# A change to a kernel

A Trainium2 kernel in Tile for eight cores. Each change is traced through the code before it is run; then its result is given, and at the end why.

## The inputs

From the reference program:

~~~python
kernel_name = 'mk_xattn_ffn_d1_seqx_r4_4d04ca'
~~~

The reference program's inputs, by name, type and shape, before any split over the cores:

~~~text
x: bfloat16 [8, 512, 256]
ctx_1024: bfloat16 [8, 512, 256]
L0_xattn_wq_w: bfloat16 [256, 256]
L0_xattn_wq_b: bfloat16 [256]
L0_xattn_wk_w: bfloat16 [256, 256]
L0_xattn_wk_b: bfloat16 [256]
L0_xattn_wv_w: bfloat16 [256, 256]
L0_xattn_wv_b: bfloat16 [256]
L0_xattn_wo_w: bfloat16 [256, 256]
L0_xattn_wo_b: bfloat16 [256]
L0_ffn_router_w: bfloat16 [8, 256]
L0_ffn_w1: bfloat16 [8, 256, 1024]
L0_ffn_w2: bfloat16 [8, 1024, 256]
~~~

## The kernel

This version passes the check below.

~~~python
import concourse.tile as tile
import concourse.bass as bass
from concourse import libnrt, mybir
F32 = mybir.dt.float32
BF = mybir.dt.bfloat16
I32 = mybir.dt.int32
U32 = mybir.dt.uint32
I16 = mybir.dt.int16
AF = mybir.ActivationFunctionType
ALU = mybir.AluOpType
AX = mybir.AxisListType
PA = libnrt.PhysicalAddress
ALL8 = ("core_a", "core_b", "hbm")
def input_shard_spec():
    return {"x": (ALL8, None, None), "ctx_1024": (ALL8, None, None)}
def kernel(tc, ins, outs):
    nc = tc.nc
    out = outs[0]
    x_d = ins["x"]
    c_d = ins["ctx_1024"]
    with (
        tc.sbuf_pool(name="const", bufs=1) as cp,
        tc.sbuf_pool(name="work", bufs=1) as wp,
        tc.psum_pool(name="ps", bufs=1) as ps,
    ):
        E = mybir.EngineType
        x_sb = cp.tile([128, 4, 256], BF, name="x_sb")
        c_sb = cp.tile([128, 4, 256], BF, name="c_sb")
        wsb = {nm: cp.tile([128, 2, 256], BF, name=nm + "_sb") for nm in ("wk", "wq", "wv", "wo")}
        def load_x(eng, dst, src, i):
            eng.dma_start(out=dst[:, 2 * i:2 * i + 2, :],
                          in_=src[0, i * 256:(i + 1) * 256, :].rearrange("(p a) d -> p a d", p=128))
        def load_w(eng, nm):
            eng.dma_start(out=wsb[nm][:], in_=ins[f"L0_xattn_{nm}_w"].rearrange("(a p) d -> p a d", p=128))
        load_x(nc.sync, x_sb, x_d, 0)
        load_x(nc.scalar, c_sb, c_d, 0)
        load_w(nc.sync, "wk")
        load_x(nc.scalar, c_sb, c_d, 1)
        load_w(nc.sync, "wq")
        nc.scalar.preload_act_table_set("natural_log_exp_and_others")
        ones = cp.tile([128, 128], BF, name="ones")
        nc.vector.memset(ones[:], 1.0)
        zeros = cp.tile([128, 512], BF, name="zeros")
        nc.vector.memset(zeros[:], 0.0)
        ident = cp.tile([128, 128], BF, name="ident")
        nc.gpsimd.affine_select(out=ident[:], in_=ones[:], pattern=[[-1, 128]], compare_op=ALU.is_equal,
                                fill=0.0, base=0, channel_multiplier=1)
        brow = cp.tile([1, 2, 256], BF, name="brow")
        bvo = cp.tile([128, 2, 256], BF, name="bvo")
        for i, nm in ((1, "wk"), (0, "wq")):
            nc.gpsimd.dma_start(out=brow[:, i, :], in_=ins[f"L0_xattn_{nm}_b"][None, :])
        load_x(nc.sync, x_sb, x_d, 1)
        load_w(nc.sync, "wv")
        load_w(nc.sync, "wo")
        for i, nm in ((2, "wv"), (3, "wo")):
            nc.sync.dma_start(out=bvo[:, i - 2, :], in_=ins[f"L0_xattn_{nm}_b"][None, :].broadcast_to([128, 256]))
        r_sb = cp.tile([8, 256], BF, name="r_sb")
        nc.sync.dma_start(out=r_sb[:], in_=ins["L0_ffn_router_w"][:, :])
        w1_sb = cp.tile([128, 8, 2, 1024], BF, name="w1_sb")
        w2_sb = cp.tile([128, 8, 8, 256], BF, name="w2_sb")
        def load_experts():
            for e in range(8):
                nc.sync.dma_start(out=w1_sb[:, e], in_=ins["L0_ffn_w1"][e].rearrange("(c p) h -> p c h", p=128))
                nc.sync.dma_start(out=w2_sb[:, e], in_=ins["L0_ffn_w2"][e].rearrange("(m p) d -> p m d", p=128))
        hm0 = cp.tile([128, 8], F32, name="hm0")
        hmask = cp.tile([128, 8], F32, name="hmask")
        nc.gpsimd.affine_select(out=hm0[:], in_=ones[:, 0:8], pattern=[[-16, 8]], compare_op=ALU.is_ge,
                                fill=0.0, base=0, channel_multiplier=1)
        nc.gpsimd.affine_select(out=hmask[:], in_=hm0[:], pattern=[[16, 8]], compare_op=ALU.is_ge,
                                fill=0.0, base=15, channel_multiplier=-1)
        epst = cp.tile([128, 1], F32, name="epst")
        nc.vector.memset(epst[:], 1e-5)
        v_aug = cp.tile([128, 4, 16, 17], BF, name="v_aug")
        nc.gpsimd.memset(v_aug[:, :, :, 16:17], 1.0)
        mone = cp.tile([128, 2], F32, name="mone")
        nc.gpsimd.memset(mone[:], -1.0)
        euler = cp.tile([128, 8], F32, name="euler")
        nc.gpsimd.memset(euler[:], 2.718281828459045)
        gatew = cp.tile([128, 8], F32, name="gatew")
        nc.gpsimd.memset(gatew[:, 0:2], 1.0)
        nc.gpsimd.memset(gatew[:, 2:8], 1e-9)
        mhalf = cp.tile([128, 2], F32, name="mhalf")
        nc.gpsimd.memset(mhalf[:], -0.5)
        triu = cp.tile([128, 128], BF, name="triu")
        nc.gpsimd.affine_select(out=triu[:], in_=ones[:], pattern=[[1, 128]], compare_op=ALU.is_gt,
                                fill=0.0, base=0, channel_multiplier=-1)
        iota0 = cp.tile([128, 512], I16, name="iota0")
        nc.gpsimd.iota(iota0[:], [[1, 512]], base=0, channel_multiplier=0, allow_small_or_imprecise_dtypes=True)
        iota8 = cp.tile([128, 8], F32, name="iota8")
        nc.gpsimd.iota(iota8[:], [[1, 8]], base=0, channel_multiplier=0, allow_small_or_imprecise_dtypes=True)
        ys = [cp.tile([128, 2, 256], BF, name=f"ys{i}") for i in range(4)]
        xsall = [cp.tile([128, 2, 768], BF, name=f"xsall{i}") for i in range(2)]
        for i in range(4):
            nc.gpsimd.memset(ys[i][:], 0.0)
        for i in range(2):
            nc.gpsimd.memset(xsall[i][:, :, 512:768], 0.0)
        def bank(shape, dt, name):
            return ps.tile(shape, dt, name=name, tag="b", bufs=3)
        def big(shape, dt, name):
            return ps.tile(shape, dt, name=name, tag="sc", bufs=2)
        def ln_stats(src):
            st = wp.tile([128, 2, 6], F32, name="st", bufs=2)
            mv = wp.tile([128, 2, 2], F32, name="mv", bufs=2)
            for a in range(2):
                nc.vector.bn_stats(out=st[:, a, :], in_=src[a])
            for a in range(2):
                nc.vector.bn_aggr(out=mv[:, a, :], in_=st[:, a, :])
            return mv
        def ln_rstd(mv, on_act, rs=None):
            if rs is None:
                rs = wp.tile([128, 2], F32, name="rs0", bufs=2)
            if on_act:
                nc.scalar.activation(rs[:], mv[:, :, 1], AF.Ln, bias=epst[:])
                nc.scalar.activation(rs[:], rs[:], AF.Exp, scale=-0.5)
            else:
                nc.vector.tensor_scalar(out=rs[:], in0=mv[:, :, 1], scalar1=1e-5, scalar2=None, op0=ALU.add)
                nc.gpsimd.tensor_tensor(out=rs[:], in0=rs[:], in1=mhalf[:], op=ALU.pow)
            return rs
        def ln_apply(src, mv, rs):
            xn = wp.tile([128, 2, 256], BF, name="xn", bufs=3)
            for a in range(2):
                nc.vector.tensor_scalar(out=xn[:, a, :], in0=src[a], scalar1=mv[:, a, 0:1], scalar2=rs[:, a:a + 1],
                                        op0=ALU.subtract, op1=ALU.mult)
            return xn
        def transpose_pair(src):
            p = bank([128, 2, 256], BF, "tpp")
            transpose_into(p, src)
            return p
        def transpose_into(p, src):
            for a in range(2):
                for c in range(2):
                    nc.tensor.transpose(p[:, c, a * 128:(a + 1) * 128], src[:, a, c * 128:(c + 1) * 128], ident[:])
        wT = {}
        def transpose_weight(nm, on_act=False):
            p = transpose_pair(wsb[nm])
            wT[nm] = cp.tile([128, 2, 256], BF, name=nm + "T")
            if on_act:
                nc.scalar.copy(wT[nm][:], p[:])
            else:
                nc.vector.tensor_copy(wT[nm][:], p[:])
        cT = cp.tile([128, 2, 512], BF, name="cT")
        kT = cp.tile([128, 2, 512], BF, name="kT")
        kz = cp.tile([128, 16, 512], BF, name="kz")
        xnT = cp.tile([128, 2, 512], BF, name="xnT")
        qT = cp.tile([128, 2, 512], BF, name="qT")
        bcol = cp.tile([128, 4], F32, name="bcol")
        rT = cp.tile([128, 2, 8], BF, name="rT")
        res = cp.tile([128, 4, 256], BF, name="res")
        def make_c(i, on_act):
            p = transpose_pair(c_sb[:, 2 * i:2 * i + 2, :])
            if on_act:
                nc.scalar.copy(cT[:, :, i * 256:(i + 1) * 256], p[:])
            else:
                nc.vector.tensor_copy(cT[:, :, i * 256:(i + 1) * 256], p[:])
        def make_bcol():
            bcp = bank([128, 4], F32, "bcp")
            for i in range(2):
                for c in range(2):
                    nc.tensor.matmul(bcp[:, 2 * i + c:2 * i + c + 1], lhsT=brow[0:1, i, c * 128:(c + 1) * 128],
                                     rhs=ones[0:1, 0:1], start=True, stop=True)
            nc.vector.tensor_copy(bcol[:], bcp[:])
        def make_k(G, on_act):
            kp = bank([128, 512], F32, "kp")
            for c in range(2):
                nc.tensor.matmul(kp[:], lhsT=wT["wk"][:, c, G * 128:(G + 1) * 128], rhs=cT[:, c, :],
                                 start=c == 0, stop=c == 1)
            if on_act:
                nc.scalar.activation(kT[:, G, :], kp[:], AF.Identity, bias=bcol[:, 2 + G:3 + G])
            else:
                nc.vector.tensor_scalar(out=kT[:, G, :], in0=kp[:], scalar1=bcol[:, 2 + G:3 + G], scalar2=None,
                                        op0=ALU.add)
        def make_kz(h):
            nc.vector.tensor_scalar(out=kz[:, h, :], in0=kT[:, h // 8, :], scalar1=hmask[:, h % 8:h % 8 + 1],
                                    scalar2=None, op0=ALU.mult)
        def q_proj(hf, Gs, on_act=False):
            for G in Gs:
                qp = bank([128, 256], F32, "qp")
                for c in range(2):
                    nc.tensor.matmul(qp[:], lhsT=wT["wq"][:, c, G * 128:(G + 1) * 128],
                                     rhs=xnT[:, c, hf * 256:(hf + 1) * 256], start=c == 0, stop=c == 1)
                if on_act:
                    nc.scalar.activation(qT[:, G, hf * 256:(hf + 1) * 256], qp[:], AF.Identity, bias=bcol[:, G:G + 1])
                else:
                    nc.vector.tensor_scalar(out=qT[:, G, hf * 256:(hf + 1) * 256], in0=qp[:],
                                            scalar1=bcol[:, G:G + 1], scalar2=None, op0=ALU.add)
        def x_src(hf):
            return [x_sb[:, 2 * hf + a, :] for a in range(2)]
        def xn_transposed(hf, xn):
            p = transpose_pair(xn)
            nc.vector.tensor_copy(xnT[:, :, hf * 256:(hf + 1) * 256], p[:])
        def make_v(a2):
            vp = bank([128, 2, 256], F32, "vp")
            for a in range(2):
                s0 = (2 * a2 + a) * 128
                for c in range(2):
                    nc.tensor.matmul(vp[:, a, :], lhsT=cT[:, c, s0:s0 + 128], rhs=wT["wv"][:, c, :],
                                     start=c == 0, stop=c == 1)
            for a in range(2):
                nc.vector.tensor_tensor(out=v_aug[:, 2 * a2 + a, :, 0:16],
                                        in0=vp[:, a, :].rearrange("p (h d) -> p h d", h=16),
                                        in1=bvo[:, 0, :].rearrange("p (h d) -> p h d", h=16), op=ALU.add)
        def make_rT():
            rTp = bank([128, 2, 8], BF, "rTp")
            for c in range(2):
                nc.tensor.transpose(rTp[:, c, :], r_sb[:, c * 128:(c + 1) * 128], ident[0:8, 0:8])
            nc.vector.tensor_copy(rT[:], rTp[:])
        scs, pts, avs, ats, rds = {}, {}, {}, {}, {}
        def qk(u):
            hf, h = divmod(u, 16)
            sc = big([128, 4, 256], F32, "sc")
            for st in range(4):
                nc.tensor.matmul(sc[:, st, :], lhsT=kz[:, h, st * 128:(st + 1) * 128],
                                 rhs=qT[:, h // 8, hf * 256:(hf + 1) * 256], start=True, stop=True)
            scs[u] = sc
        def ex(u):
            pt = wp.tile([128, 4, 256], BF, name="pt", bufs=5)
            nc.scalar.activation(pt[:], scs.pop(u)[:], AF.Exp, scale=0.25)
            pts[u] = pt
        def av(u):
            hf, h = divmod(u, 16)
            G, j = divmod(h, 8)
            if j == 0:
                avs[hf, G] = ps.tile([128, 2, 8, 17], F32, name="av", bufs=1)
                if G == 0:
                    ats[hf] = wp.tile([128, 2, 256], BF, name="at", bufs=2)
                    rds[hf] = wp.tile([128, 2, 2, 8, 1], F32, name="rd", bufs=2)
            o = avs[hf, G]
            pt = pts.pop(u)
            for a in range(2):
                for st in range(4):
                    nc.tensor.matmul(o[:, a, j, :], lhsT=pt[:, st, a * 128:(a + 1) * 128],
                                     rhs=v_aug[:, st, h, :], start=st == 0, stop=st == 3)
            if j == 7:
                rd = rds[hf][:, G]
                nc.vector.reciprocal(rd, o[:, :, :, 16:17])
                nc.vector.tensor_tensor(
                    out=ats[hf][:, :, G * 128:(G + 1) * 128].rearrange("p a (h d) -> p a h d", h=8),
                    in0=o[:, :, :, 0:16], in1=rd.broadcast_to([128, 2, 8, 16]), op=ALU.mult)
        bad = {}
        def keep_warm(b, n):
            for _ in range(n):
                nc.tensor.matmul(b[:], lhsT=zeros[:, 0:128], rhs=zeros[:], start=True, stop=True)
        def check_rows(hf, r):
            rd = rds[hf][:].rearrange("p g a h o -> p (g a h o)")
            cl = wp.tile([128, 32], F32, name="cl", bufs=2)
            ok = wp.tile([128, 32], BF, name="ok", bufs=2)
            nc.vector.tensor_scalar(out=cl[:], in0=rd, scalar1=1e-30, scalar2=1e25, op0=ALU.max, op1=ALU.min)
            okc = wp.tile([128, 1], BF, name="okc", bufs=2)
            nc.vector.scalar_tensor_tensor(out=ok[:], in0=cl[:], scalar=1.0, in1=rd, op0=ALU.mult, op1=ALU.is_equal,
                                           accum_out=okc[:])
            yield
            cnt = bank([128, 512], F32, "cnt")
            keep_warm(cnt, 2 * hf)
            nc.tensor.matmul(cnt[:, 0:1], lhsT=ones[:], rhs=okc[:], start=True, stop=True)
            toti = wp.tile([1, 1], I32, name="toti", bufs=2)
            nc.vector.tensor_scalar(out=toti[:], in0=cnt[0:1, 0:1], scalar1=-1.0, scalar2=4096.0, op0=ALU.mult, op1=ALU.add)
            yield
            bad[hf] = nc.values_load(toti[0:1, 0:1], min_val=0, max_val=4096,
                                     skip_runtime_bounds_check_because="a count of 4096 zeros and ones")
            if hf:
                keep_warm(bank([128, 512], F32, "idle"), 2)
            yield
            with tc.If(bad[hf] != 0, label=f"guard{hf}"):
                one = ps.tile([128, 512], F32, name="av", bufs=1) if hf else bank([128, 512], F32, "one")
                safe_attention(hf, one)
                redo = project(hf, r, one)
                if hf:
                    step(redo)
                else:
                    drain(redo)
            yield
        def safe_attention(hf, sc):
            tp = sc[:].bitcast(BF)[:, 0:512].rearrange("p (s t) -> p s t", s=4)
            with tc.For_i(0, 8) as j:
                for G in range(2):
                    for a in range(2):
                        nc.tensor.matmul(sc[:], lhsT=qT[:, G, hf * 256 + a * 128:hf * 256 + (a + 1) * 128],
                                         rhs=kz[:, bass.ds(j + 8 * G, 1), :].rearrange("p o s -> p (o s)"),
                                         start=True, stop=True)
                        mx = wp.tile([128, 1], F32, name="gmx")
                        nc.vector.reduce_max(out=mx[:], in_=sc[:], axis=AX.X)
                        sh = wp.tile([128, 512], F32, name="gsh")
                        nc.vector.tensor_scalar(out=sh[:], in0=sc[:], scalar1=mx[:], scalar2=0.25,
                                                op0=ALU.subtract, op1=ALU.mult)
                        prt = wp.tile([128, 2, 512], BF, name="gpr")
                        pr = prt[:, 0, :]
                        nc.gpsimd.tensor_tensor(out=pr, in0=euler[:, 0:1].broadcast_to([128, 512]), in1=sh[:],
                                                op=ALU.pow)
                        for st in range(4):
                            nc.tensor.transpose(tp[:, st, :], pr[:, st * 128:(st + 1) * 128], ident[:])
                        pt = prt[:, 1, :].rearrange("p (s t) -> p s t", s=4)
                        nc.vector.tensor_copy(pt, tp)
                        for st in range(4):
                            nc.tensor.matmul(sc[:, 0:17], lhsT=pt[:, st, :],
                                             rhs=v_aug[:, st, bass.ds(j + 8 * G, 1), :].rearrange("p o d -> p (o d)"),
                                             start=st == 0, stop=st == 3)
                        rd = wp.tile([128, 1], F32, name="grd")
                        nc.vector.reciprocal(rd[:], sc[:, 16:17])
                        nc.vector.tensor_scalar(out=ats[hf][:, a, bass.ds(j * 16 + G * 128, 16)], in0=sc[:, 0:16],
                                                scalar1=rd[:], scalar2=None, op0=ALU.mult)
        def project(hf, r, one=None):
            if "x2" not in r:
                r.update(aT=wp.tile([128, 2, 256], BF, name="aT", bufs=2),
                         x2=wp.tile([128, 2, 256], F32, name="x2", bufs=2),
                         st=wp.tile([128, 2, 6], F32, name="st", bufs=2),
                         mv=wp.tile([128, 2, 2], F32, name="mv", bufs=2),
                         rs=wp.tile([128, 2], F32, name="rs", bufs=2))
            aT, x2, st, mv, rs = (r[k] for k in ("aT", "x2", "st", "mv", "rs"))
            for a in range(2 if one is None or hf == 0 else 0):
                nc.gpsimd.tensor_tensor(out=x2[:, a, :], in0=x_sb[:, 2 * hf + a, :], in1=bvo[:, 1, :], op=ALU.add)
            if one is None:
                p = transpose_pair(ats[hf])
                nc.vector.tensor_copy(aT[:], p[:])
            else:
                p = one[:].bitcast(BF)[:, 0:512].rearrange("p (c t) -> p c t", c=2)
                transpose_into(p, ats[hf])
                nc.vector.tensor_copy(aT[:], p)
            yield
            if one is None:
                op = [bank([128, 256], F32, "op")[:] for _ in range(2)]
            else:
                op = [one[:, a * 256:(a + 1) * 256] for a in range(2)]
            for a in range(2):
                for G in range(2):
                    nc.tensor.matmul(op[a], lhsT=aT[:, G, a * 128:(a + 1) * 128], rhs=wT["wo"][:, G, :],
                                     start=G == 0, stop=G == 1)
                nc.vector.tensor_tensor(out=x2[:, a, :], in0=op[a], in1=x2[:, a, :], op=ALU.add)
                if hf == 0 or a:
                    for b in range(a if hf == 0 else 0, 2 if a else 1):
                        nc.vector.bn_stats(out=st[:, b, :], in_=x2[:, b, :])
                if a:
                    for b in range(2):
                        nc.vector.bn_aggr(out=mv[:, b, :], in_=st[:, b, :])
                    ln_rstd(mv, False, rs)
                yield
        def chain(hf, r):
            yield from project(hf, r)
            mv, rs = r["mv"], r["rs"]
            src = [r["x2"][:, a, :] for a in range(2)]
            xn = ln_apply(src, mv, rs)
            yield
            p2 = transpose_pair(xn)
            xT = wp.tile([128, 2, 256], BF, name="xT", bufs=2)
            nc.vector.tensor_copy(xT[:], p2[:])
            yield
            lp = bank([128, 2, 8], F32, "lp")
            for a in range(2):
                for c in range(2):
                    nc.tensor.matmul(lp[:, a, :], lhsT=xT[:, c, a * 128:(a + 1) * 128], rhs=rT[:, c, :],
                                     start=c == 0, stop=c == 1)
            top = wp.tile([128, 2, 8], F32, name="top", bufs=2)
            idx = wp.tile([128, 2, 8, 1], U32, name="idx", bufs=2)
            for a in range(2):
                nc.vector.max(out=top[:, a, :], in_=lp[:, a, :])
            for a in range(2):
                nc.vector.max_index(out=idx[:, a, :, 0], in_max=top[:, a, :], in_values=lp[:, a, :])
            cmp = wp.tile([128, 2, 2, 2, 8], F32, name="cmp", bufs=2)
            for q, o in ((0, ALU.is_equal), (1, ALU.is_gt)):
                nc.vector.tensor_tensor(out=cmp[:, q], in0=iota8[:, None, None, :].broadcast_to([128, 2, 2, 8]),
                                        in1=idx[:, :, 0:2, :].broadcast_to([128, 2, 2, 8]), op=o)
            mk = wp.tile([128, 2, 2, 8], BF, name="mk", bufs=2)
            cv = cmp[:].rearrange("p q a k e -> p (q a) k e")
            nc.vector.tensor_tensor(out=mk[:].rearrange("p q a e -> p (q a) e"), in0=cv[:, :, 0, :], in1=cv[:, :, 1, :],
                                    op=ALU.add)
            dl = wp.tile([128, 2, 8], F32, name="dl", bufs=2)
            nc.vector.tensor_tensor(out=dl[:], in0=top[:], in1=top[:, :, 0:1].broadcast_to([128, 2, 8]), op=ALU.subtract)
            yield
            pp = bank([128, 4, 1, 8], F32, "pp")
            for i, terms in enumerate((
                ((triu, 0, 0), (ones, 1, 0), (ones, 1, 1)),
                ((ones, 0, 0), (triu, 0, 1), (ones, 1, 0), (ones, 1, 1)),
                ((ones, 0, 0), (ones, 0, 1)),
                ((ones, 1, 0), (ones, 1, 1)),
            )):
                for j, (w, q, a) in enumerate(terms):
                    nc.tensor.matmul(pp[:, i, 0, :], lhsT=w[:], rhs=mk[:, q, a, :], start=j == 0,
                                     stop=j == len(terms) - 1)
            gk = wp.tile([128, 2, 2, 8], F32, name="gk", bufs=2)
            nc.vector.tensor_tensor(out=gk[:], in0=cmp[:, 0], in1=pp[:, 0:2].broadcast_to([128, 2, 2, 8]), op=ALU.mult)
            ni = wp.tile([1, 8], I32, name="ni", bufs=2)
            nc.vector.tensor_scalar(out=ni[:], in0=pp[0:1, 2, 0, :], scalar1=1.0, scalar2=256.0, op0=ALU.max, op1=ALU.min)
            gp = wp.tile([128, 4], F32, name="gp", bufs=2)
            nc.vector.reduce_sum(out=gp[:], in_=gk[:].rearrange("p a k e -> p (a k) e"), axis=AX.X)
            ofi = wp.tile([1, 8], I32, name="ofi", bufs=2)
            nc.vector.tensor_scalar(out=ofi[:], in0=pp[0:1, 3, 0, :], scalar1=512.0, scalar2=None, op0=ALU.min)
            r.update(ni=ni, ofi=ofi, gp=gp, dl=dl)
            d0 = wp.tile([128, 2, 512], BF, name="d0", bufs=2)
            dis = wp.tile([128, 2, 512], BF, name="dis", bufs=2)
            r.update(d0=d0, dis=dis)
            for a in range(2):
                nc.vector.tensor_scalar(out=d0[:, a, :], in0=iota0[:], scalar1=gp[:, 2 * a:2 * a + 1], scalar2=None,
                                        op0=ALU.is_equal)
                nc.vector.tensor_scalar(out=dis[:, a, :], in0=iota0[:], scalar1=gp[:, 2 * a + 1:2 * a + 2],
                                        scalar2=None, op0=ALU.is_equal)
                nc.vector.tensor_tensor(out=dis[:, a, :], in0=dis[:, a, :], in1=d0[:, a, :], op=ALU.add)
                yield
            for c in range(2):
                xg = bank([128, 512], F32, "xg")
                for a in range(2):
                    nc.tensor.matmul(xg[:], lhsT=xn[:, a, c * 128:(c + 1) * 128], rhs=dis[:, a, :],
                                     start=a == 0, stop=a == 1)
                    if hf == 0 and a == 0:
                        yield
                if c and hf:
                    nc.scalar.copy(xsall[hf][:, c, 0:512], xg[:])
                else:
                    nc.vector.tensor_copy(xsall[hf][:, c, 0:512], xg[:])
                yield
        def combine_matrix(hf, r):
            P = nc.gpsimd
            dl = r["dl"]
            if hf == 0:
                es = r["es"]
            else:
                es = wp.tile([128, 2, 8], F32, name="es", bufs=2)
                th = wp.tile([128, 2, 8], F32, name="th")
                td = wp.tile([128, 2, 8], F32, name="td")
                nc.scalar.activation(th[:], dl[:], AF.Tanh, scale=0.5)
                nc.vector.tensor_scalar(out=td[:], in0=th[:], scalar1=-1.0, scalar2=1.0, op0=ALU.mult, op1=ALU.add)
                nc.vector.reciprocal(td[:], td[:])
                nc.vector.scalar_tensor_tensor(out=es[:], in0=th[:], scalar=1.0, in1=td[:], op0=ALU.add, op1=ALU.mult)
            ew = wp.tile([128, 2, 8], F32, name="ew", bufs=2)
            P.tensor_tensor(out=ew[:], in0=es[:], in1=gatew[:, None, :].broadcast_to([128, 2, 8]), op=ALU.mult)
            h = 4
            while h:
                P.tensor_tensor(out=ew[:, :, 0:h], in0=ew[:, :, 0:h], in1=ew[:, :, h:2 * h], op=ALU.add)
                h //= 2
            zi = wp.tile([128, 2, 1], F32, name="zi", bufs=2)
            P.tensor_tensor(out=zi[:], in0=ew[:, :, 0:1], in1=mone[:].unsqueeze(2), op=ALU.pow)
            cw = wp.tile([128, 2, 2], F32, name="cw", bufs=2)
            P.tensor_tensor(out=cw[:], in0=es[:, :, 0:2], in1=zi[:].broadcast_to([128, 2, 2]), op=ALU.mult)
            cb = wp.tile([128, 2, 2], BF, name="cb", bufs=2)
            P.tensor_tensor(out=cb[:, :, 0], in0=cw[:, :, 0], in1=cw[:, :, 1], op=ALU.subtract)
            P.tensor_copy(cb[:, :, 1], cw[:, :, 1])
            yield
            gt = ps.tile([128, 4], F32, name="gt", tag="av", bufs=1)
            for b in range(4):
                for a in range(2):
                    for k, oh in enumerate(("d0", "dis")):
                        nc.tensor.matmul(gt[:, b:b + 1], lhsT=r[oh][:, a, b * 128:(b + 1) * 128], rhs=cb[:, a, k:k + 1],
                                         start=a + k == 0, stop=a + k == 2)
            gs = wp.tile([128, 4], F32, name="gs", bufs=2)
            nc.vector.tensor_copy(gs[:], gt[:])
            yield
            S = wp.tile([128, 4, 256], BF, name="S", bufs=2)
            r["S"] = S
            for b2 in range(2):
                sp = bank([128, 2, 256], BF, "sp")
                for b in range(2):
                    for a in range(2):
                        nc.tensor.transpose(sp[:, b, a * 128:(a + 1) * 128],
                                            r["dis"][:, a, (2 * b2 + b) * 128:(2 * b2 + b + 1) * 128], ident[:])
                for b in range(2):
                    g = gs[:, 2 * b2 + b:2 * b2 + b + 1]
                    if b2:
                        nc.scalar.activation(S[:, 2 * b2 + b, :], sp[:, b, :], AF.Identity, scale=g)
                    else:
                        nc.vector.tensor_scalar(out=S[:, b, :], in0=sp[:, b, :], scalar1=g, scalar2=None, op0=ALU.mult)
                yield
        def loads(eng, ap, lo, hi):
            _, vals = nc.values_load_multi_w_load_instructions(
                ap, engines=[eng.engine], min_val=lo, max_val=hi,
                skip_runtime_bounds_check_because="counts are clamped and offsets are partial sums of 512 one-hots")
            return vals
        shapes = {}
        def prep(hf, r, eng):
            n = loads(eng, r["ni"][0:1, 0:8], 1, 256)
            p = {nc.tensor: [], nc.scalar: [(256, 4)], nc.vector: [(256, 2)]}[eng]
            regs = [eng.shape_register(hf * 8 + e) for e in range(8)]
            for q in range(2):
                eng.move_shape(regs[4 * q:4 * q + 4], [[(1, n[e])] + p for e in range(4 * q, 4 * q + 4)])
            shapes[hf, eng] = regs
            if eng is nc.scalar and hf == 0:
                yield
                regs = [eng.shape_register(16 + e) for e in range(8)]
                for q in range(2):
                    eng.move_shape(regs[4 * q:4 * q + 4], [[(1, n[e]), (256, 2)] for e in range(4 * q, 4 * q + 4)])
                shapes["y"] = regs
        offs = {}
        def prep_off(hf, r, eng):
            offs[hf, eng] = loads(eng, r["ofi"][0:1, 0:8], 0, 512)
        fs = {}
        def f_x(hf, e):
            if e == 0:
                fs["x", hf, e] = xsall[hf][:, :, 0:256]
                return
            xs = wp.tile([128, 2, 256], BF, name="xs", bufs=4)
            nc.vector.tensor_copy(xs[:], xsall[hf][:, :, bass.ds(offs[hf, nc.vector][e], 256)])
            fs["x", hf, e] = xs
        def f_w1(hf, e, q):
            P, A = shapes[hf, nc.tensor][e], shapes[hf, nc.scalar][e]
            xs = fs["x", hf, e]
            if q == 0:
                fs["h", hf, e] = wp.tile([128, 8, 256], BF, name="hT", bufs=3)
            hT = fs["h", hf, e]
            hp = big([128, 4, 256], F32, "hp")
            for m in range(4):
                for c in range(2):
                    k = (4 * q + m) * 128
                    nc.tensor.matmul(hp[:, m, :].shape_from_register(P), lhsT=w1_sb[:, e, c, k:k + 128],
                                     rhs=xs[:, c, :].shape_from_register(P), start=c == 0, stop=c == 1)
            nc.scalar.activation(hT[:, 4 * q:4 * q + 4, :].shape_from_register(A), hp[:].shape_from_register(A), AF.Gelu)
        def f_w2(hf, e, ycat, copier, mid):
            P = shapes[hf, nc.tensor][e]
            hT = fs["h", hf, e]
            if hf and e == 7:
                for c, eng in ((0, nc.vector), (1, nc.scalar)):
                    yp = bank([128, 256], F32, "yp")
                    nc.tensor.matmul(yp[:], lhsT=zeros[:, 0:128], rhs=zeros[:, 0:256], start=True, stop=False)
                    for m in range(8):
                        nc.tensor.matmul(yp[:].shape_from_register(P), lhsT=w2_sb[:, e, m, c * 128:(c + 1) * 128],
                                         rhs=hT[:, m, :].shape_from_register(P), start=False, stop=m == 7)
                    dst = ycat[:, c, bass.ds(offs[hf, eng][e], 256)]
                    if c:
                        nc.scalar.copy(dst, yp[:])
                    else:
                        nc.vector.tensor_copy(dst, yp[:])
                return
            yp = bank([128, 2, 256], F32, "yp")
            for c in range(2):
                if c:
                    mid()
                for m in range(8):
                    nc.tensor.matmul(yp[:, c, :].shape_from_register(P), lhsT=w2_sb[:, e, m, c * 128:(c + 1) * 128],
                                     rhs=hT[:, m, :].shape_from_register(P), start=m == 0, stop=m == 7)
            ysb = ys[e % 4]
            if hf == 0:
                V = shapes["y"][e]
                nc.scalar.activation(ysb[:].shape_from_register(V), yp[:].shape_from_register(V), AF.Identity)
            else:
                V = shapes[hf, nc.vector][e]
                nc.vector.tensor_copy(ysb[:].shape_from_register(V), yp[:].shape_from_register(V))
            copier.tensor_copy(ycat[:, :, bass.ds(offs[hf, copier][e], 256)], ysb[:])
        def f_end(hf, r, ycat):
            y = wp.tile([128, 4, 256], BF, name="y", bufs=2)
            tps = []
            for b2 in range(2):
                tp = bank([128, 2, 256], BF, "tp")
                tps.append(tp)
            for c in range(2):
                for bb in range(4):
                    nc.tensor.transpose(tps[bb // 2][:, bb % 2, c * 128:(c + 1) * 128],
                                        ycat[:, c, bb * 128:(bb + 1) * 128], ident[:])
            nc.vector.tensor_copy(y[:, 0:2, :], tps[0][:])
            nc.scalar.copy(y[:, 2:4, :], tps[1][:])
            yield
            fo = [bank([128, 256], F32, "fo") for _ in range(2)]
            for b2 in range(2):
                for a in range(2):
                    for b in range(2 * b2, 2 * b2 + 2):
                        nc.tensor.matmul(fo[a][:], lhsT=r["S"][:, b, a * 128:(a + 1) * 128], rhs=y[:, b, :],
                                         start=b == 0, stop=b == 3)
            for a in range(2):
                nc.vector.tensor_tensor(out=res[:, 2 * hf + a, :], in0=fo[a][:], in1=r["x2"][:, a, :], op=ALU.add)
                yield
        def step(g):
            if g is not None:
                next(g, None)
        def drain(g):
            for _ in g:
                pass
        every = cp.tile([128, 8, 4, 256], BF, name="every")
        rank = nc.sync.partition_id()
        rank2 = nc.partition_id()
        exch = {}
        def send(hf):
            if "cc" not in exch:
                exch["ctx"] = tc.collective(replica_groups=[list(range(8))], shared_outs=[every[:]], sems=8)
                exch["cc"] = exch["ctx"].__enter__()
            cc = exch["cc"]
            cols = slice(2 * hf, 2 * hf + 2)
            for arm in tc.SwitchCoreId([E.Pool]):
                phys = int(arm) % 128
                chip = phys - phys % 8
                log = {p: libnrt.physical_to_logical_core_id(p, arm.node_id_4) for p in range(chip, chip + 8)}
                me = log[phys] % 8
                root = [p for p in log if log[p] == log[phys] - me][0]
                if me == 0:
                    n = {log[p] % 8: libnrt.get_dma_mask_from_physical(p, root).bit_count() for p in log if p != root}
                    if hf == 0:
                        cc.wait_entry_barrier(synchronizes=[])
                        cc.wait_inc(cc.sems[0], sum(n.values()), acquire=[every[:, 1:8, cols, :]])
                    else:
                        for r in range(1, 8):
                            cc.wait_inc(cc.sems[r], n[r], acquire=[every[:, r, cols, :]])
                else:
                    pa = PA.from_phys(root, node_id=arm.node_id_4)
                    cc.remote_dma(every[:, me, cols, :], res[:, cols, :], remote_sem=cc.sems[me if hf else 0],
                                  pid=pa.pnc, routing_id=pa.rid,
                                  dma_engine_mask=libnrt.get_dma_mask_from_physical(phys, root))
            def store(eng, r):
                src = every[:, r, cols, :] if r else res[:, cols, :]
                eng.dma_start(out=out[r, hf * 256:(hf + 1) * 256].rearrange("(p a) d -> p a d", p=128), in_=src)
            if hf == 0:
                with tc.If(rank == 0):
                    for r in range(8):
                        store(nc.sync, r)
            else:
                with tc.If(rank2 == 0):
                    for r in range(8):
                        store((nc.scalar, nc.sync, nc.gpsimd)[r % 3], r)
        def finish_exchange():
            exch["ctx"].__exit__(None, None, None)
        with tc.manual_schedule(engines={E.PE, E.Activation, E.DVE}):
            warm = bank([128, 512], F32, "warm")
            for _ in range(5):
                nc.tensor.matmul(warm[:], lhsT=ones[:], rhs=zeros[:], start=True, stop=True)
            mv = ln_stats(x_src(0))
            make_c(0, False)
            wkp = transpose_pair(wsb["wk"])
            wT["wk"] = cp.tile([128, 2, 256], BF, name="wkT")
            rs = ln_rstd(mv, True)
            xn = ln_apply(x_src(0), mv, rs)
            nc.vector.tensor_copy(wT["wk"][:], wkp[:])
            make_c(1, True)
            xn_transposed(0, xn)
            transpose_weight("wq", True)
            make_bcol()
            kp = [bank([128, 512], F32, "kp") for _ in range(2)]
            def k_first(i):
                for c in range(2):
                    nc.tensor.matmul(kp[i][:], lhsT=wT["wk"][:, c, 0:128], rhs=cT[:, c, :], start=c == 0, stop=c == 1)
            k_first(0)
            nc.vector.tensor_scalar(out=kz[:, 0, :], in0=kp[0][:], scalar1=bcol[:, 2:3], scalar2=hmask[:, 0:1],
                                    op0=ALU.add, op1=ALU.mult)
            q_proj(0, [0], True)
            k_first(1)
            nc.scalar.activation(kT[:, 0, :], kp[1][:], AF.Identity, bias=bcol[:, 2:3])
            transpose_weight("wv")
            make_kz(1)
            make_kz(2)
            qk(0)
            qk(1)
            make_kz(3)
            make_v(0)
            load_experts()
            r0, r1 = {}, {}
            c0 = chain(0, r0)
            g0, g1 = check_rows(0, r0), check_rows(1, r1)
            sc0, sm0 = (lambda: step(c0)), (lambda: step(m0))
            sg0, sg1 = (lambda: step(g0)), (lambda: step(g1))
            def gate0():
                r0["es"] = wp.tile([128, 2, 8], F32, name="es", bufs=2)
                nc.scalar.activation(r0["es"][:], r0["dl"][:], AF.Exp)
            m0 = combine_matrix(0, r0)
            pa = prep(0, r0, nc.scalar)
            ln = {}
            def ln_a():
                ln["mv"] = ln_stats(x_src(1))
                ln["rs"] = ln_rstd(ln["mv"], False)
            def ln_b():
                ln["xn"] = ln_apply(x_src(1), ln["mv"], ln["rs"])
            todo = {
                1: [lambda: make_v(1)],
                2: [lambda: make_k(1, False)],
                4: [lambda: q_proj(0, [1])],
                6: [ln_a],
                8: [ln_b],
                10: [lambda: xn_transposed(1, ln["xn"])],
                11: [lambda: q_proj(1, [0])],
                12: [lambda: q_proj(1, [1])],
                13: [lambda: transpose_weight("wo")],
                14: [make_rT],
                15: [sg0],
                16: [sc0],
                17: [sc0],
                17.5: [sg0],
                18.5: [sc0],
                19: [sg0],
                20: [sg0, sc0],
                22.5: [sc0],
                23.5: [sc0],
                25.5: [sc0, sc0, lambda: prep_off(0, r0, nc.gpsimd)],
                26: [lambda: prep_off(0, r0, nc.vector), lambda: gate0()],
                27: [sm0],
                27.5: [sc0],
                28: [sc0],
                29.5: [sc0, sc0, lambda: f_x(0, 0)],
                31.5: [lambda: drain(prep(0, r0, nc.tensor))],
                30: [lambda: step(pa)],
                31: [lambda: step(pa)],
            }
            pend = []
            for u in range(32):
                if u + 2 < 32:
                    qk(u + 2)
                ex(u)
                for f in todo.get(u + 0.5, []):
                    f()
                pend.append(u)
                if u >= 3 and (u % 8 or u < 8):
                    for _ in range(2):
                        if pend:
                            av(pend.pop(0))
                if u + 4 < 16:
                    make_kz(u + 4)
                for f in todo.get(u, []):
                    f()
            while pend:
                av(pend.pop(0))
            sg1()
            f_x(0, 1)
            ycat = [wp.tile([128, 2, 768], BF, name="ycat", bufs=2) for _ in range(2)]
            def experts(hf, side, copier):
                def at(*key):
                    for f in side.get(key, []):
                        f()
                f_w1(hf, 0, 0)
                f_w1(hf, 0, 1)
                if hf:
                    f_x(hf, 4)
                at("w1", 0)
                for e in range(8):
                    if e + 1 < 8:
                        f_w1(hf, e + 1, 0)
                        at("mid", e + 1)
                        f_w1(hf, e + 1, 1)
                        at("w1", e + 1)
                    f_w2(hf, e, ycat[hf], copier(e), lambda: at("w2m", e))
                    at("w2", e)
                    if 0 < e < 4:
                        f_x(hf, e + 4)
            c1 = chain(1, r1)
            m1 = combine_matrix(1, r1)
            e0 = f_end(0, r0, ycat[0])
            s1, sm0, sm1 = (lambda: step(c1)), (lambda: step(m0)), (lambda: step(m1))
            experts(0, {
                ("w1", 0): [sg1, s1],
                ("w1", 1): [sg1, sg1, lambda: f_x(0, 2), lambda: f_x(0, 3), s1, s1],
                ("w1", 2): [lambda: f_x(0, 4), sm0],
                ("w2", 1): [s1, sm0],
                ("mid", 3): [lambda: keep_warm(bank([128, 512], F32, "idle"), 1), s1],
                ("w2m", 2): [s1],
                ("w2", 2): [sm0],
                ("w2m", 3): [s1, s1],
                ("w2", 5): [lambda: prep_off(1, r1, nc.vector), lambda: drain(prep(1, r1, nc.scalar)),
                            lambda: drain(prep(1, r1, nc.vector))],
                ("w1", 7): [s1, s1],
                ("w2", 6): [lambda: f_x(1, 0), lambda: drain(prep(1, r1, nc.tensor)), lambda: f_x(1, 1),
                            lambda: f_x(1, 2)],
                ("w2", 7): [lambda: f_x(1, 3), sm1],
            }, lambda e: nc.gpsimd)
            drain(c1)
            prep_off(1, r1, nc.gpsimd)
            se0 = lambda: step(e0)
            experts(1, {
                ("w2", 1): [se0, lambda: prep_off(1, r1, nc.scalar)],
                ("w2", 2): [se0, se0, se0, lambda: send(0)],
                ("w2", 3): [sm1],
                ("w2", 4): [sm1],
                ("w2", 5): [sm1, lambda: drain(m1)],
            }, lambda e: nc.vector if e > 5 else nc.gpsimd)
            drain(f_end(1, r1, ycat[1]))
            send(1)
            finish_exchange()
~~~

## The check

Each version is built for the chip and then run in the instruction-level simulator with its race detector on. The run must end, and the outputs must be finite and agree with the reference within bounds. A version can fail by a data race, a semaphore race, a deadlock, NaN or inf, wrong values, a read of memory that it has not written, or a refusal by the build. The simulator fills memory that was never written with NaN and refuses most reads of bytes that still belong to an earlier tile. Tile gives a tile its slot at its first write; tiles of one tag take their slots in the order in which the code first writes them, while other ready work may be reordered; a deadlock over slots is found when the kernel is built. The race detector takes semaphore waits and drains, with what follows from them, as order. Queue order serves between TensorE's matmuls and transposes, except in the row-tile case below; on another engine it does not order a compute instruction's write after an earlier compute instruction's read, whatever the distance. It also counts as data races, when nothing orders them, two engines on one PSUM bank and 32-partition quadrant, reads included; two matmuls from different row tiles of one tiling mode into one bank and quadrant; and two Pool instructions in which different Q7 cores both read or both write the same 16 partitions, the cores being counted from each operand's start partition. A wait on an engine's compute instruction covers its earlier compute instructions. Most reads of SBUF or PSUM bytes last written under another tensor's name are refused, padding included.

## Change 1, to the kernel above

~~~diff
--- before.py
+++ after.py
@@ -452,10 +452,10 @@
                                             r["dis"][:, a, (2 * b2 + b) * 128:(2 * b2 + b + 1) * 128], ident[:])
                 for b in range(2):
                     g = gs[:, 2 * b2 + b:2 * b2 + b + 1]
-                    if b2:
+                    if b2 and hf == 0:
                         nc.scalar.activation(S[:, 2 * b2 + b, :], sp[:, b, :], AF.Identity, scale=g)
                     else:
-                        nc.vector.tensor_scalar(out=S[:, b, :], in0=sp[:, b, :], scalar1=g, scalar2=None, op0=ALU.mult)
+                        nc.vector.tensor_scalar(out=S[:, 2 * b2 + b, :], in0=sp[:, b, :], scalar1=g, scalar2=None, op0=ALU.mult)
                 yield
         def loads(eng, ap, lo, hi):
             _, vals = nc.values_load_multi_w_load_instructions(
@@ -733,12 +733,13 @@
                 ("w2m", 2): [s1],
                 ("w2", 2): [sm0],
                 ("w2m", 3): [s1, s1],
+                ("w2", 4): [sm1],
                 ("w2", 5): [lambda: prep_off(1, r1, nc.vector), lambda: drain(prep(1, r1, nc.scalar)),
                             lambda: drain(prep(1, r1, nc.vector))],
                 ("w1", 7): [s1, s1],
                 ("w2", 6): [lambda: f_x(1, 0), lambda: drain(prep(1, r1, nc.tensor)), lambda: f_x(1, 1),
                             lambda: f_x(1, 2)],
-                ("w2", 7): [lambda: f_x(1, 3), sm1],
+                ("w2", 7): [lambda: f_x(1, 3)],
             }, lambda e: nc.gpsimd)
             drain(c1)
             prep_off(1, r1, nc.gpsimd)
@@ -746,9 +747,7 @@
             experts(1, {
                 ("w2", 1): [se0, lambda: prep_off(1, r1, nc.scalar)],
                 ("w2", 2): [se0, se0, se0, lambda: send(0)],
-                ("w2", 3): [sm1],
-                ("w2", 4): [sm1],
-                ("w2", 5): [sm1, lambda: drain(m1)],
+                ("w1", 0): [sm1, sm1, sm1],
             }, lambda e: nc.vector if e > 5 else nc.gpsimd)
             drain(f_end(1, r1, ycat[1]))
             send(1)
~~~

### Trace

1. The hunks, in order.
   - Hunk 1, `combine_matrix`: ScalarE scales S only when `b2 and hf == 0`. The VectorE branch now writes `S[:, 2 * b2 + b, :]` instead of `S[:, b, :]`. It touches S, sp (tag "b", 3 banks) and gs.
   - Hunk 2, `experts(0, ...)`: key `("w2", 4)` gets `sm1`, and `("w2", 7)` loses it. It touches th, td, es, ew, zi, cw, cb.
   - Hunk 3, `experts(1, ...)`: three `sm1` at `("w1", 0)` replace one each at `("w2", 3)`, `("w2", 4)`, `("w2", 5)` and the drain. It touches gt (tag "av", one slot), gs, sp, S.

2. Hunk 1, indices. With hf=0, b2=0 the writes are S[0], S[1], as before. With hf=0, b2=1 ScalarE writes S[2], S[3]. With hf=1, VectorE writes 0,1 then 2,3. All four blocks are written for both halves, each with `g = gs[:, 2 * b2 + b:2 * b2 + b + 1]`. No block is written twice or left out.

3. Is the new VectorE form legal? It reads one PSUM tensor, sp in bf16, takes a [128,1] fp32 SBUF pointer scalar, and writes bf16 to SBUF. The Trainium skill's PSUM page lets VectorE read any dtype at element alignment and forbids only a second PSUM tensor input; b·256 bf16 elements is aligned. The 4-byte write rule concerns PSUM outputs, and S is in SBUF. The arithmetic equals Identity with a scale.

4. Hunk 2: does `dl = r["dl"]` exist at `("w2", 4)`? `r.update(ni=ni, ofi=ofi, gp=gp, dl=dl)` stands in chain segment 7. Steps of c1: segment 1 at w1-0; 2 and 3 at w1-1; 4 at w2-1; 5 at mid-3; 6 at w2m-2; 7 and 8 at `("w2m", 3): [s1, s1]`. That hook runs inside `f_w2(0, 3)`, ahead of w2-4. The key is therefore present and dl has been written; a KeyError is excluded. `sm1` and `m1` are bound before `experts(0, ...)`, and neither dict has a duplicate key.

5. Does the earlier first segment overwrite anything? It first-writes es, ew, zi, cw and cb for hf=1; each has bufs=2, one slot per half. th and td are used only for hf=1. The m0 steps are at todo 27, w1-2, w2-1 and w2-2, so m0 has ended before w2-4.

6. Hunk 3: does m1 still finish? Its yields come after cb, after gs, and after each of two b2 trips: four. The calls are one at w2-4 plus three at w1-0. After the fourth yield only the exhausted loop remains, so dropping `drain(m1)` loses nothing. `r["S"]` is set in the third segment, before `f_end(1, r1, ycat[1])`.

7. Are d0 and dis complete? Segments 7 and 8 write both a planes at w2m-3; the xg readers are in 9 and 10 at w1-7, then `drain(c1)`. Their bufs=2 keeps the halves apart.

8. Can tag "av" block? Its order is the attention tiles, then the guard tile at w1-1 of expert half 0, then gt0 at w1-2, then gt1. gt0's reader `nc.vector.tensor_copy(gs[:], gt[:])` comes much earlier on VectorE, so the slot is free. Each gt column closes its group before the next column's start, so clearing the bank's bits hurts no open sum.

9. Can tag "b" block? At w1-0 the preceding users are xg and the yp tiles of half 0, whose readers are already earlier in ScalarE and VectorE order. `se0` starts only at w2-1. The two sp tiles are each read by VectorE right after their transposes. No writer waits on a later reader.

10. Does the early gt create a cycle through Pool? TensorE waits for cb; cb needs es, made by VectorE and ScalarE at w2-4. The Pool copies to ycat wait for ysb of half 0, already queued ahead. `send(0)` needs res, which follows the e0 steps at w2-2, later than gt1 on both TensorE and VectorE. The waits all point backwards; the cost is at most a stall.

11. Does S for half 1 hit S of half 0, still to be read at `f_end(0)`? `S = wp.tile([128, 4, 256], BF, name="S", bufs=2)` gives two slots, so S0 survives until `fo`. gs has two as well.

12. PSUM sharing: formerly ScalarE read the second sp of half 1; now VectorE reads it alone after the transposes, with Tile's dependency tracking ordering TensorE and VectorE on that bank. At `f_x(1, 4)`, before the hook, xs reuses the slot of half 0's expert 7, whose matmuls are already issued.

13. Weighing: the riskiest new access is VectorE's write of S[2], S[3] for half 1, closed by the index `2 * b2 + b`; the riskiest move is the early `dl` read, closed by `("w2m", 3): [s1, s1]`. No fault was found, so a pass is forecast, the remaining doubt being the Pool order chosen by the scheduler.

Verdict before the run: it passes the check (chance of passing: 92 in 100).

### Result

The version passed the check.

## Why change 1 passed

A near version read memory that it had not written, or went out of bounds:

~~~text
concourse.bass_interp.WorkerFailure: Worker process crashed during simulation: 3 (exit code 1)
Worker 3 raised RuntimeError: Attempt to read data for sbuf tensor S_1947 (id: 207) accessed memory that's uninitialized
~~~

From that version to this one:

~~~diff
--- before.py
+++ after.py
@@ -456,5 +456,5 @@
                         nc.scalar.activation(S[:, 2 * b2 + b, :], sp[:, b, :], AF.Identity, scale=g)
                     else:
-                        nc.vector.tensor_scalar(out=S[:, b, :], in0=sp[:, b, :], scalar1=g, scalar2=None, op0=ALU.mult)
+                        nc.vector.tensor_scalar(out=S[:, 2 * b2 + b, :], in0=sp[:, b, :], scalar1=g, scalar2=None, op0=ALU.mult)
                 yield
         def loads(eng, ap, lo, hi):
~~~

The easiest place to break was the gate-scaled matrix of half 1. After the change `if b2 and hf == 0:` sends both `b2` trips of half 1 to VectorE, whose old destination `S[:, b, :]` was right only because `b2` was always 0 there. The line that keeps it right is `nc.vector.tensor_scalar(out=S[:, 2 * b2 + b, :], ...)`: the two trips write blocks 0, 1 and then 2, 3, so all four exist before `f_end` reads `r["S"][:, b, a * 128:(a + 1) * 128]` for `b` from 0 to 3.

The near version differs only in that index. There the second trip of half 1 writes blocks 0 and 1 again, and blocks 2 and 3 stay unwritten. S has `bufs=2`, so half 1 has its own slot. The message, "Attempt to read data for sbuf tensor S_1947 ... uninitialized", names an S; that it is half 1's is likely, since ScalarE still fills blocks 2 and 3 of half 0.

The deciding rule, every block written before its read, comes from the check and the message. The earlier schedule holds too: the eighth `s1` falls at `("w2m", 3)`, before `sm1` at `("w2", 4)`, and four `sm1` cover the four yields of `m1`.

On a chip. No chip run of this version is shown, and a pass in the simulator leaves that open.

The trace in hindsight. Step 2 decided it, with the write indices 0, 1 and 2, 3 for half 1; step 11 supports it with two slots. Recounted: step 4's chain segments (`dl` stored in segment 7), step 6's four yields and step 12's reuse of expert 7's xs slot all hold. The pass settles, for this build and simulator run, the doubt in step 13 about the Pool order chosen by the scheduler. No step rested on left-out lines.

To carry over. When a branch condition is narrowed so that more loop trips reach the other arm, recheck every index there that relied on the old condition, and list which blocks of the output each trip writes before they are read.
